# A change to a kernel

A Trainium2 kernel in raw Bass. Each change is traced through the code before it is run; then its result is given, and at the end why.

## The inputs

From the reference program:

~~~python
kernel_name = 'mk_recurrent_d2_jaxref_r8_8e7c6c'
~~~

The reference program's inputs, by name, type and shape:

~~~text
L0_attn_x: float32 [1, 2048, 128]
L0_attn_Wq: float32 [128, 128]
L0_attn_bq: float32 [128]
L0_attn_Wk: float32 [128, 128]
L0_attn_bk: float32 [128]
L0_attn_Wv: float32 [128, 128]
L0_attn_bv: float32 [128]
L0_ffn_Wqkv: float32 [384, 128]
L0_ffn_bqkv: float32 [384]
L0_ffn_Wo: float32 [128, 128]
L0_ffn_bo: float32 [128]
L0_ffn_g1: float32 [128]
L0_ffn_be1: float32 [128]
L0_ffn_g2: float32 [128]
L0_ffn_be2: float32 [128]
L0_ffn_Wg: float32 [8, 128]
L0_ffn_W1: float32 [8, 128, 512]
L0_ffn_b1: float32 [8, 512]
L0_ffn_W2: float32 [8, 512, 128]
L0_ffn_b2: float32 [8, 128]
L1_attn_W_qkv: float32 [128, 384]
L1_attn_W_out: float32 [128, 128]
L1_ffn_g1: float32 [128]
L1_ffn_g2: float32 [128]
L1_ffn_Wq: float32 [128, 128]
L1_ffn_Wkc: float32 [32, 128]
L1_ffn_Wvc: float32 [32, 128]
L1_ffn_Wo: float32 [128, 128]
L1_ffn_Wr: float32 [8, 128]
L1_ffn_expert_bias: float32 [8]
L1_ffn_sW1: float32 [128, 128]
L1_ffn_sW2: float32 [128, 128]
L1_ffn_sW3: float32 [128, 128]
L1_ffn_eW1: float32 [8, 128, 128]
L1_ffn_eW2: float32 [8, 128, 128]
L1_ffn_eW3: float32 [8, 128, 128]
~~~

## The kernel

This version passes the check below. Parts that the changes do not touch are left out, as marked.

~~~python
from contextlib import ExitStack
import concourse.bass as bass
from concourse import mybir
P = 128
T = 2048
NT = T // P
D = 128
F32 = mybir.dt.float32
F32R = mybir.dt.float32r
BF16 = mybir.dt.bfloat16
I32 = mybir.dt.int32
U32 = mybir.dt.uint32
ALU = mybir.AluOpType
ACT = mybir.ActivationFunctionType
AX = mybir.AxisListType
# ... lines 16 to 22 left out
CS = 64
NC = T // CS
H1 = 16
D1 = D // H1
VZ = 6 * D1
GC = NC // 4
HG = 4
# ... lines 30 to 32 left out
HM = 4
DM = D // HM
SCM = float(DM) ** -0.5
R_ROWS = 3 * DM
M_ROWS = R_ROWS + 2
# ... lines 38 to 46 left out
MU = HM * T // 512
MAX_START = 9
# ... lines 49 to 59 left out
TG = 4
NG = NT // TG
# ... lines 62 to 66 left out
    def take(self, *shape):
        words = 1
        for d in shape:
            words *= d
        assert self.at + words <= self.size, (self.at, words, self.size)
        a = self.tensor[:, self.at:self.at + words]
        self.at += words
        names = "abcd"[:len(shape)]
        if len(shape) == 1:
            return a
        return a.rearrange(f"p ({' '.join(names)}) -> p {' '.join(names)}", **dict(zip(names, shape)))
class Link:
    def __init__(self, engine, sem):
        self.engine, self.sem, self.n = engine, sem, 0
# ... lines 81 to 88 left out
def at(a, i):
# ... lines 90 to 93 left out
    return one.rearrange(f"p o {names} -> p (o {names.split()[0]}) {' '.join(names.split()[1:])}")
def over_tiles(engine, tile, ahead):
    tile(0, 0, first=True, more=ahead < NT)
    tile(1, 1)
    with engine.Fori(1, NT // 2 - 1) as j:
        for parity in range(2):
            tile(j * 2 + parity, parity)
    tile(NT - 2, 0, more=ahead < 2)
# ... lines 102 to 109 stand in the diff
    return [p for p, tiles in enumerate(PIECES) if t in tiles][0]
def rounds_at(slot):
    return [r for r in range(NR) if slot == ROUND_SLOT[r]]
def cuts(sizes):
    at, found = 0, []
    for n in sizes:
        found.append((at, at + n))
        at += n
    return found
def bass_recurrent_two_layers(nc, A, out):
    with ExitStack() as ctx:
        def sb(name, shape, dt=F32):
            return ctx.enter_context(nc.sbuf_tensor(name, shape, dt))
        def sem(name):
            return ctx.enter_context(nc.semaphore(name))
        ps = ctx.enter_context(nc.psum_tensor("ps", [P, 8, 512], F32))
        slots_in = nc.dram_tensor("slots_in", [WINDOWS * P, D], F32, kind="Internal").ap()
        slots_out = nc.dram_tensor("slots_out", [WINDOWS * P, D], F32, kind="Internal").ap()
        chunk_sums = nc.dram_tensor("chunk_sums", [NC, 2 * D], F32, kind="Internal").ap()
        region = Region(sb("region", [P, REGION]), REGION)
        x = sb("x", [P, NT, D])
        xn = sb("xn", [P, NT, D])
        xnT = sb("xnT", [P, T])
# ... lines 133 to 147 left out
        ident = sb("ident", [P, P])
        ones = sb("ones", [P, P])
        before = sb("before", [P, P])
# ... lines 151 to 153 left out
        mask4 = sb("mask4", [P, HG])
# ... lines 155 to 196 left out
        wq1, wk1, wv1, wout1, wmq, wmo, wr = (wl1[:, a:b] for a, b in cuts([D, D, D, D, D + 2 * DM, D, E1]))
# ... lines 198 to 207 left out
        sm = region.take(2, H1, CS)
        p1T = region.take(H1 // 2, P)
# ... lines 210 to 213 left out
        k4 = region.take(2, GC, HG, CS)
        xsum = region.take(NC)
        xcum = region.take(NC)
# ... lines 217 to 222 stand in the diff
        crossT = region.take(T)
        qtile2 = region.take(2, HM, M_ROWS)
        o1T = y[:, :, :].rearrange("p t d -> p (t d)")
        region.reset()
        om = region.take(NT, D)
        sp = region.take(SUM_RING, HM * P)
        mxp = region.take(HM, MU // HM)
        negm = region.take(HM)
        oT = region.take(HM * P)
# ... lines 232 to 236 left out
        qm, qr = qmr[:, 0:2, :], qmr[:, 2:4, :]
        kr = sb("kr", [P, T], F32R)
# ... lines 239 to 255 left out
        s_x = [sem(f"s_x{g}") for g in range(NG)]
# ... lines 257 to 270 left out
        o_done = sem("o_done"); og_ready = sem("og_ready"); og_stored = sem("og_stored")
        gathered = [sem(f"gathered{g}") for g in range(NG)]
        s_out = sem("s_out"); fin_ready = sem("fin_ready")
# ... lines 274 to 280 stand in the diff
        qk_ready = sem("qk_ready"); cv_ready = sem("cv_ready"); o1_ready = sem("o1_ready")
        nx_ready = sem("nx_ready"); wmq_ready = sem("wmq_ready"); rstdq_ready = sem("rstdq_ready"); q_high_ready = sem("q_high_ready"); q_low_ready = sem("q_low_ready")
        mx_filled = sem("mx_filled"); mx_read = sem("mx_read"); m_turned = sem("m_turned")
        tile_ready = sem("tile_ready"); q_turned = sem("q_turned"); qm_ready = sem("qm_ready")
# ... lines 285 to 300 left out
        def bank(n):
            return ps[:, n, :]
# ... lines 303 to 310 left out
        after = {EARLY + 1: [("added", 0), ("added", 1)],
                 EARLY + 2: [("added", 2), ("added", 3), ("scaled", 0), ("scaled", 1)],
                 EARLY + 3: [("inputs", 0), ("inputs", 1), ("scaled", 2), ("scaled", 3)],
                 EARLY + 4: [("inputs", 2), ("inputs", 3), ("gate", 0), ("gate", 1), ("gate", 2), ("gate", 3)],
                 EARLY + 5: [("gated", 0), ("gated", 1), ("gated", 2), ("xn1", 0), ("xn1", 1), ("xn1", 2)],
                 EARLY + 6: [("gated", 3), ("xn1", 3)]}
        late_order = [("scores", EARLY)]
        for i in range(EARLY, NT):
            if i + 1 < NT:
                late_order.append(("scores", i + 1))
            late_order.append(("values", i))
            late_order += after.get(i, [])
        attention_fill = {stage: NG + n for n, stage in enumerate(
            b for b in early_order + late_order if b[0] in ("values", "mha", "turn_y", "logits", "ranks"))}
        D_FILLS = dict(zip(
            ("xnT", "attention", "omT", "mo", "nx2T", "lg1"),
# ... lines 327 to 353 stand in the diff
            drained_before[b] = drained_by[fills[n - 1]] if n else 0
            drained_by[b] = drained_before[b] + drains[b[0]]
        tokens = lambda g: slice(512 * g, 512 * (g + 1))
        slot_of = lambda m: 4 * (m // 2 % 2) + 2 * (m // 4) + m % 2
        rows = lambda r, n: r.unsqueeze(1).broadcast_to([P, n, D])
        block = ctx.enter_context(nc.Block())
        @block.sync
        def _(sp):
# ... lines 362 to 368 left out
            sp.dma_start(slots_in.rearrange("(w p) d -> p w d", p=P),
                         zeros[:, :].unsqueeze(1).broadcast_to([P, WINDOWS, D])).then_inc(s_zeroed, 16)
# ... lines 371 to 374 left out
            sp.dma_start(wl1[:, :], A["wl1"]).then_inc(s_w1, 16)
            sp.dma_start(rows1[:, :], A["rows1"].partition_broadcast(P)).then_inc(s_w1, 16)
            sp.dma_start(rg1_col[:, :], A["g1c"]).then_inc(s_w1, 16)
            sp.dma_start(e13[:, :, :], A["e13"]).then_inc(s_w1, 16)
            sp.dma_start(e2[:, :, :], A["e2"]).then_inc(s_w1, 16)
# ... lines 380 to 398 left out
        def _(pool):
# ... lines 400 to 418 left out
            pool.sem_inc(s_const, 1)
            def inverse_deviation(n, g, eps):
                r = each_group[g]
                pool.wait_ge(var_ready[n], TG * (g + 1))
# ... lines 423 to 425 left out
                else:
                    link(pool.tensor_tensor(rstd[:, r], vare[:, r], mhalf[:, r], ALU.pow))
                    link(pool.tensor_tensor(shift[:, r], mv[:, r, 0], rstd[:, r], ALU.mult))
                    pool.tensor_scalar(shift[:, r], shift[:, r], -1.0, None, ALU.mult).then_inc(rstd_ready[n], 1)
            def inverse_root(n, g, eps):
                r = each_group[g]
                pool.wait_ge(var_ready[n], TG * (g + 1))
# ... lines 433 to 439 left out
            for g, r in enumerate(each_group):
                pool.wait_ge(xn_ready, TG * (g + 1))
                pool.tensor_tensor(y[:, r, :], xn[:, r, :], rows(bo_row, TG), ALU.add).then_inc(y0_ready, 1)
# ... lines 443 to 470 left out
            pool.sem_inc(mask_ready, 1)
# ... lines 472 to 487 left out
            for g in range(NG):
                inverse_deviation(3, g, 1e-5)
            pool.wait_ge(rstd_ready[3], NG)
            link(pool.tensor_tensor(msq[:, :], mv[:, :, 1], rstd[:, :], ALU.mult))
            link(pool.tensor_tensor(msq[:, :], msq[:, :], rstd[:, :], ALU.mult))
            link(pool.tensor_scalar(msq[:, :], msq[:, :], 1e-6, None, ALU.add))
            pool.tensor_tensor(rstdq[:, :], msq[:, :], mhalf[:, :], ALU.pow).then_inc(rstdq_ready, 1)
            pool.wait_ge(s_w1, 80)
            pool.tensor_scalar(wmq, wmq, rg1_col[:, 0:1], None, ALU.mult).then_inc(wmq_ready, 1)
# ... lines 497 to 502 stand in the diff
                pool.wait_ge(high_ready, g + 1)
                pool.tensor_copy(ka[:, r, 2 * DM:3 * DM], ka[:, r, 0:DM]).then_inc(ka_ready, 1)
                pool.tensor_tensor(ka[:, r, DM:2 * DM].bitcast(F32R), kv, ka[:, r, 0:DM], ALU.subtract).then_inc(ka_ready, 1)
            def cross_product(g):
                pool.wait_ge(f_drained, max(drained_by["cum", 0], drained_by["q1", g]))
                if g >= 2:
                    pool.wait_ge(f_filled, fill_of["cross", g - 2] + 1)
                pool.tensor_tensor(qk[:, g % 2, :].rearrange("p (c s) -> p c s", s=CS),
                                   q1T[:, tokens(g)].rearrange("p (c s) -> p c s", s=CS),
                                   cums[:, 0, GC * g:GC * (g + 1)].unsqueeze(2).broadcast_to([P, GC, CS]), ALU.mult).then_inc(qk_ready, 1)
            def expert_halves(n):
                for e in range(3 * n, 3 * n + 3):
                    pool.wait_ge(eh_ready, e + 1)
                    pool.tensor_tensor(el[e], e13[:, e, :], eh[e].bitcast(F32), ALU.subtract).then_inc(el_ready, 1)
            def cross_added(g):
# ... lines 518 to 524 stand in the diff
            def whole_sum(i, p, first):
                tiles = PIECES[p]
                o = sp[:, p % SUM_RING, :]
                held = lambda t: pm[:, t // 2 % HELD, t % 2 * HM * P:(t % 2 + 1) * HM * P]
# ... lines 529 to 550 left out
        def _(dve):
# ... lines 552 to 558 left out
            def normalise(n, g, src, dst, ready=None):
                dve.wait_ge(var_ready[n], TG * (g + 1))
# ... lines 561 to 573 left out
            for g in range(NG + 2):
# ... lines 575 to 579 left out
                if g - 2 >= 0:
                    drain(D_FILLS["xnT"] + g - 2, xnT[:, 512 * (g - 2):512 * (g - 1)])
# ... lines 582 to 590 left out
            def norm(g):
                r = each_group[g]
                dve.wait_ge(yn_ready, TG * (g + 1))
                link(dve.tensor_tensor(y[:, r, :], y[:, r, :], rows(g1_row, TG), ALU.mult))
                dve.tensor_tensor(y[:, r, :], y[:, r, :], rows(be1_row, TG), ALU.add).then_inc(y_ready, TG)
            def router(_):
# ... lines 597 to 605 left out
                dve.tensor_tensor(onehot[:, :, :].rearrange("p e t -> p t e"), down_e[:, :, :],
                                  best[:, :].unsqueeze(2).broadcast_to([P, NT, E0]), ALU.is_equal).then_inc(onehot_ready, 1)
            def places(_):
# ... lines 609 to 616 left out
                dve.sem_inc(d_drained, 1)
# ... lines 618 to 630 left out
            def row_max(i):
# ... lines 632 to 636 left out
                dve.tensor_scalar(nmax[:, i:i + 1], rmax[:, i:i + 1], -float(D) ** -0.5, None, ALU.mult).then_inc(nmax_ready, 1)
            def attention_out(i):
# ... lines 639 to 642 left out
                dve.scalar_tensor_tensor(out=s0[:, i, :], in0=bank(k % 2)[:, 0:D], scalar=rinv[:, i:i + 1], in1=bv_row,
                                         op0=ALU.mult, op1=ALU.add).then_inc(d_drained, 1)
            turned_y = lambda g: drain(attention_fill["turn_y", g], yT[:, 512 * g:512 * (g + 1)])
            steps = dict(scores=row_max, values=attention_out, mha=residual, norm=norm, turn_y=turned_y, logits=router, ranks=places)
# ... lines 647 to 676 left out
            def experts_added(g):
                r = each_group[g]
                dve.wait_ge(gathered[g], 16 * TG)
                link(dve.tensor_tensor(moe[:, r, :], y[:, r, :], moe[:, r, :], ALU.add))
                variances(2, g, moe)
            def gate_inputs(g):
                r = each_group[g]
                dve.wait_ge(zn_ready, TG * (g + 1))
                link(dve.tensor_tensor(moe[:, r, :], moe[:, r, :], rows(g2_row, TG), ALU.mult))
                dve.tensor_tensor(moe[:, r, :], moe[:, r, :], rows(be2_row, TG), ALU.add).then_inc(z_ready, 1)
            def gated(g):
                r = each_group[g]
                dve.wait_ge(g_ready, g + 1)
                dve.wait_ge(d_drained, attention_fill["values", TG * g + TG - 1] + 1)
                link(dve.tensor_tensor(moe[:, r, :], moe[:, r, :], s0[:, r, :], ALU.mult))
                dve.tensor_tensor(x[:, r, :], x[:, r, :], moe[:, r, :], ALU.add).then_inc(x1_ready, 1)
                dve.wait_ge(x1_ready, g + 1)
                variances(3, g, x)
            steps = dict(scores=row_max, values=attention_out, added=experts_added, inputs=gate_inputs, gated=gated)
# ... lines 696 to 698 left out
            def drain1(stage, g, dst, src):
                dve.wait_ge(f_filled, fill_of[stage, g] + 1)
                return dve.tensor_copy(dst, src)
            def turned1(g):
                drain1("turn1", g, xnT[:, tokens(g)], bank(1)).then_inc(f_drained, 1)
            def queries1(g):
                drain1("q1", g, q1T[:, tokens(g)], bank(1)).then_inc(f_drained, 1)
            def values1(g):
                if g >= 2:
                    dve.wait_ge(pv_done, TG * (g - 1))
                else:
                    dve.wait_ge(zeros_ready, 1)
                drain1("v1", g, vz[CS:P, g % 2, :, :].rearrange("p n (x h d) -> p n x h d", x=3, h=2)[:, :, 0:3:2, 1, :],
                       bank(1)[CS:P, :].rearrange("p (n e d) -> p n e d", e=2, d=D1)).then_inc(f_drained, 1)
            def high_keys(g):
                r = each_group[g]
                dve.wait_ge(f_drained, drained_by["qkv", 2 * g + 1])
                dve.tensor_copy(ka[:, r, 0:DM].bitcast(F32R), qkv[:, r, D:D + DM]).then_inc(high_ready, 1)
            def keys_turned(g):
                drain1("kaT", g, kr[0:M_ROWS, tokens(g)], bank(1)[0:M_ROWS, :]).then_inc(f_drained, 1)
            def chunk_sums(_):
                dve.wait_ge(f_drained, drained_by["turn1", 3])
# ... lines 721 to 723 left out
                dve.tensor_tensor(xcum[:, :], xcum[:, :], xsum[:, :], ALU.subtract).then_inc(xsum_ready, 1)
            def cumulated(_):
                dve.wait_ge(f_filled, fill_of["cum", 0] + 1)
                link.mark(dve.tensor_copy(cums[:, 0, :], bank(1)[:, 0:NC]))
                link(dve.tensor_scalar(cums[:, 1, :], bank(1)[:, NC:2 * NC], 0.25, None, ALU.mult))
                dve.sem_inc(f_drained, 1)
            def cross_weighted(g):
                dve.wait_ge(f_drained, drained_by["cross", g])
                c_ = crossT[:, tokens(g)].rearrange("p (c s) -> p c s", s=CS)
# ... lines 733 to 747 stand in the diff
                    return
                parts = bank(0).rearrange("p (k c) -> p k c", k=2)
                dve.wait_ge(pv_done, i + 1)
# ... lines 751 to 766 stand in the diff
                dve.wait_ge(tile_ready, i + 1)
                dve.tensor_reduce(negm[:, :], mxp[:, :, :], AX.X, ALU.max, negate=True).then_inc(m_step, 1)
                dve.wait_ge(m_step, i * MSTEPS + 1)
                dve.tensor_copy(high.bitcast(F32R), negm[:, :]).then_inc(m_step, 1)
                dve.wait_ge(m_step, i * MSTEPS + 2)
                dve.tensor_tensor(low.bitcast(F32R), negm[:, :], high, ALU.subtract).then_inc(m_step, 1)
            def last_sum(i):
                dve.wait_ge(round_done, i * NR + NR - SUM_RING)
                dve.wait_ge(p_whole, i * PAIRS + PAIRS)
                dve.tensor_tensor(sp[:, (NR - 1) % SUM_RING, :], pm[:, (PAIRS - 1) % HELD, 0:HM * P],
                                  pm[:, (PAIRS - 1) % HELD, HM * P:2 * HM * P], ALU.add).then_inc(last_sum_ready, 1)
            OSTEPS = 3
            def shared_out(i):
                dve.wait_ge(o_turned, i + 1)
                o4 = bank(7).rearrange("p (h c) -> p h c", h=HM)
                parts = o4[:, :, 0:PARTS * DM].rearrange("p h (g d) -> p h d g", g=PARTS)
                dve.reciprocal(rsm[:, :], o4[:, :, PARTS * DM]).then_inc(om_read, 1)
                dve.tensor_reduce(ol[:, :, :], parts, AX.X, ALU.add).then_inc(om_read, 1)
                dve.wait_ge(om_read, OSTEPS * i + 2)
                dst = at(om, i).rearrange("p (h d) -> p h d", h=HM)
                dve.tensor_tensor(dst, ol[:, :, :], rsm[:, :].unsqueeze(2).broadcast_to([P, HM, DM]), ALU.mult).then_inc(om_read, 1)
            def query_tile(i, parity):
                q = at(qkv, i)[:, 0:D].rearrange("p (h d) -> p h d", h=HM)
# ... lines 790 to 809 stand in the diff
                        last_sum(i - 1)
                    if t == OUT_SLOT and not first:
                        shared_out(i - 1)
# ... lines 813 to 816 left out
            for g in range(4):
                drain(D_FILLS["omT"] + g, xnT[:, 512 * g:512 * (g + 1)])
            nx2 = om
            for g in range(NG + 1):
# ... lines 821 to 828 left out
                if g >= 1:
                    dve.wait_ge(rstd_ready[4], g)
                    for t in range(TG * (g - 1), TG * g):
                        dve.scalar_tensor_tensor(out=nx2[:, t, :], in0=xn[:, t, :], scalar=rstd[:, t:t + 1], in1=rg2_row,
                                                 op0=ALU.mult, op1=ALU.mult).then_inc(nx_ready, 1)
            for g in range(4):
                drain(D_FILLS["nx2T"] + g, xnT[:, 512 * g:512 * (g + 1)])
            k = D_FILLS["lg1"]
            dve.wait_ge(d_filled, k + 1)
            dve.tensor_tensor(lg1[:, :, :], bank(k % 2)[:, 0:NT * E1].rearrange("p (t e) -> p t e", t=NT),
                              eb_row.unsqueeze(1).broadcast_to([P, NT, E1]), ALU.add).then_inc(d_drained, 1)
# ... lines 840 to 868 left out
            def expert_rows(j, e):
# ... lines 870 to 873 left out
                dve.tensor_tensor(h1T[:, e % 2, :], sg[:, e % 2, :], bank(2 * (e % 2) + 1), ALU.mult).then_inc(h1T_ready, 1)
            def add_expert(j, e):
# ... lines 876 to 878 left out
                for t in range(q_):
# ... lines 880 to 883 left out
                    dve.scalar_tensor_tensor(out=a_, in0=bank(4 + e % 2)[:, t * P:(t + 1) * P], scalar=c_, in1=a_,
                                             op0=ALU.mult, op1=ALU.add).then_inc(e_read, 1)
            def finish(j):
                some = slice(j * (CH // P), (j + 1) * (CH // P)) if isinstance(j, int) else bass.ds(j * (CH // P), CH // P)
                dve.wait_ge(g1_ready, j + 1)
                dve.tensor_tensor(y[:, some, :], y[:, some, :], s0[:, some, :], ALU.mult).then_inc(prod_ready, 1)
                dve.wait_ge(prod_ready, j + 1)
                dve.tensor_tensor(y[:, some, :], y[:, some, :], x[:, some, :], ALU.add).then_inc(fin_ready, 1)
            def mixture(j):
# ... lines 893 to 900 left out
                dve.sem_inc(acc_ready, 1)
# ... lines 902 to 906 left out
        def _(act):
# ... lines 908 to 910 left out
            def projected(n):
                for g in range(4):
                    k = A_FILLS["proj"] + 4 * n + g
                    act.wait_ge(a_filled, k + 1)
                    if n < 3:
                        act.activation(dst[n][:, 512 * g:512 * (g + 1)], bank(2 + k % 2), ACT.Identity,
                                       bias=cols0[:, n:n + 1], scale=1.0).then_inc(a_drained, 1)
                    else:
                        act.activation(v[:, 4 * g:4 * g + 4, :].rearrange("p t d -> p (t d)"), bank(2 + k % 2),
                                       ACT.Copy).then_inc(a_drained, 1)
            def normalise(n, g, src, dst, ready):
                act.wait_ge(rstd_ready[n], g + 1)
                for t in range(TG * g, TG * (g + 1)):
                    act.activation(dst[:, t, :], src[:, t, :], ACT.Identity, bias=shift[:, t:t + 1],
                                   scale=rstd[:, t:t + 1]).then_inc(ready, 1)
# ... lines 926 to 942 left out
            def turned(i, blocks):
                for b in blocks:
# ... lines 945 to 947 left out
                    act.activation(probT[:, k % 2, 0:n], bank(2 + k % 2)[:, 0:n], ACT.Copy).then_inc(a_drained, 1)
                    turn[0] += 1
            waiting = []
            def score(i):
                waiting.append(i)
# ... lines 953 to 960 left out
            steps = dict(scores=score, values=value)
# ... lines 962 to 964 left out
            with act.Fori(0, GROUPS) as i:
                for b in range(GROUP):
                    act.wait_ge(h_done, i * GROUP + b + 1)
                    act.activation(hb[:, b, :], bank(2 + b), ACT.Copy).then_inc(hb_ready, 1)
# ... lines 969 to 973 left out
            steps = dict(scores=score, values=value, gate=gate,
                         scaled=lambda g: normalise(2, g, moe, moe, zn_ready),
                         xn1=lambda g: normalise(3, g, x, xn, xn_ready))
            for stage, i in late_order:
# ... lines 978 to 991 stand in the diff
                    act.wait_ge(pv_done, TG * (g - 1))
                else:
                    act.wait_ge(zeros_ready, 1)
                act.activation(vz[0:CS, g % 2, :, :].rearrange("p n (x h d) -> p n x h d", x=3, h=2)[:, :, 0:3:2, 0, :],
                               bank(1)[0:CS, :].rearrange("p (n e d) -> p n e d", e=2, d=D1), ACT.Copy).then_inc(f_drained, 1)
            def projected1(u):
                W3 = D + 2 * DM
                act.wait_ge(rstdq_ready, 1)
                act.wait_ge(f_filled, fill_of["qkv", u] + 1)
                for n in range(2):
                    ins = act.activation(qkv[:, 2 * u + n, :], bank(1)[:, W3 * n:W3 * (n + 1)], ACT.Copy,
                                         scale=rstdq[:, 2 * u + n:2 * u + n + 1])
                ins.then_inc(f_drained, 1)
            def expert_halves(n):
                for e in range(3 * n, 3 * n + 3):
                    act.activation(eh[e], e13[:, e, :], ACT.Copy).then_inc(eh_ready, 1)
            def cross(g):
                act.wait_ge(f_filled, fill_of["cross", g] + 1)
                act.activation(crossT[:, tokens(g)], bank(1), ACT.Tanh, scale=0.5 * SC1).then_inc(f_drained, 1)
            def chunk_exponents(i):
                act.wait_ge(s_read, i + 1)
                act.activation(sm[:, i % 2, :, :], sm[:, i % 2, :, :], ACT.Exp, scale=SC1).then_inc(p_ready, 1)
            def chunk_turned(i):
                act.wait_ge(p_turned, i + 1)
                if i >= 1:
                    act.wait_ge(pv_done, i)
# ... lines 1018 to 1029 stand in the diff
                    act.wait_ge(mx_filled, (i - 1) * MU)
                act.activation(qm[0:R_ROWS, parity, :], bank(7)[0:R_ROWS, :], ACT.Copy).then_inc(qm_ready, 1)
            def maxima(i, parity):
                act.wait_ge(m_turned, i + 1)
                act.activation(qr[0:M_ROWS, parity, :], bank(7)[0:M_ROWS, :], ACT.Copy).then_inc(mr_ready, 1)
            def probabilities(i, k, first):
# ... lines 1036 to 1048 left out
                act.activation(pm[:, k % HELD, :], ps[:, b:b + 2, :].rearrange("p b c -> p (b c)"), ACT.Exp, scale=SCM).then_inc(p_whole, 1)
            def sums(i):
                act.wait_ge(round_done, i * NR + NR)
                if not isinstance(i, int) or i > 0:
                    act.wait_ge(o_turned, i)
                act.activation(oT[:, :], bank(6), ACT.Copy).then_inc(oT_ready, 1)
            def query_tile(i, parity, first=False):
                if not first:
                    act.wait_ge(m_turned, i - 1)
# ... lines 1058 to 1068 stand in the diff
                    query_tile(i + 2, parity)
                for k in range(PAIRS):
                    if k == SUM_PAIR and not first:
                        sums(i - 1)
                    if k == QUERY_SLOT // 2 and still(i, 2):
                        queries(i + 2, parity)
                    probabilities(i, k, first)
                    if k == TURN_SLOT // 2 and more:
                        maxima(i + 1, 1 - parity)
            over_tiles(act, shared_tile, 1)
            sums(NT - 1)
            for g in range(4):
                k = A_FILLS["s1"] + g
                act.wait_ge(a_filled, k + 1)
                act.activation(s0[:, 4 * g:4 * g + 4, :].rearrange("p t d -> p (t d)"), bank(2 + k % 2), ACT.Copy).then_inc(a_drained, 1)
            for j in range(NCH):
                act.wait_ge(d_drained, D_FILLS["nx2T"] + j + 1)
                act.activation(xh[:, CH * j:CH * (j + 1)], xnT[:, CH * j:CH * (j + 1)], ACT.Copy).then_inc(xh_ready, 1)
# ... lines 1087 to 1108 left out
        def _(pe):
# ... lines 1110 to 1129 left out
            for g in range(4):
                pe.wait_ge(d_drained, D_FILLS["xnT"] + g + 1)
                pe.matmul(a_fill(g), W["vf"], xnT[:, 512 * g:512 * (g + 1)], start=True, stop=True).then_inc(a_filled, 1)
            def project(_):
                for n, w in ((4, W["k"]), (8, W["q"])):
                    for g in range(4):
                        pe.matmul(a_fill(n + g), w, xnT[:, 512 * g:512 * (g + 1)], start=True, stop=True).then_inc(a_filled, 1)
# ... lines 1137 to 1147 left out
            def turn_y(g):
                o = d_fill(attention_fill["turn_y", g])
                pe.wait_ge(y_ready, TG * (g + 1))
# ... lines 1151 to 1153 left out
            def logits(_):
                o = d_fill(attention_fill["logits", 0])
                pe.wait_ge(d_drained, attention_fill["turn_y", NG - 1] + 1)
# ... lines 1157 to 1204 left out
            steps = dict(scores=scores, values=values, mha=mha, project=project, turn_y=turn_y, logits=logits, ranks=ranks)
# ... lines 1206 to 1257 left out
            pe.wait_ge(s_w1, 80)
# ... lines 1259 to 1261 left out
            pe.wait_ge(mask_ready, 1)
            def fill(stage, g):
                pe.wait_ge(f_drained, drained_before[stage, g])
                return bank(1)
            def turn_next(g):
                o = fill("turn1", g)
                for t in range(TG):
                    pe.wait_ge(xn_ready, NT + TG * g + t + 1)
# ... lines 1270 to 1275 stand in the diff
            def values1(g):
                o = fill("v1", g)
                heads = wv1.rearrange("p (m h d) -> p m h d", h=2, d=D1)
                for c in range(GC):
                    for h in range(2):
                        ins = pe.matmul(o[CS * h:CS * (h + 1), CS * c:CS * (c + 1)], xnT[:, CS * (GC * g + c):CS * (GC * g + c + 1)],
                                        heads[:, :, h, :], start=True, stop=True)
                ins.then_inc(f_filled, 1)
            def project1(u):
# ... lines 1285 to 1289 left out
                ins.then_inc(f_filled, 1)
            def turn_keys(g):
# ... lines 1292 to 1295 left out
                ins.then_inc(f_filled, 1)
            def cumulate(_):
                o = fill("cum", 0)
                pe.wait_ge(xsum_ready, 1)
                pe.matmul(o[:, 0:NC], wk1, xcum[:, :], start=True, stop=True)
                pe.matmul(o[:, NC:2 * NC], wv1, xcum[:, :], start=True, stop=True).then_inc(f_filled, 1)
            def cross(g):
                o = fill("cross", g)
                pe.wait_ge(qk_ready, g + 1)
# ... lines 1305 to 1311 stand in the diff
                    pe.matmul(bank(4 + 2 * p + b).rearrange("p (h s) -> p h s", s=CS), ident_b[:, :],
                              amask_b[:, :].unsqueeze(1).broadcast_to([P, H1 // 2, CS]), start=True, stop=False, skip_group_check=True)
                n = HG * CS
                for k in range(2):
                    for b in range(2):
                        r = slice(32 * (2 * k + b), 32 * (2 * k + b + 1))
                        for c in range(2):
                            ins = pe.matmul(ps[CS * c:CS * (c + 1), 4 + 2 * p + b, n * k:n * (k + 1)],
                                            q1T[r, P * i + CS * c:P * i + CS * (c + 1)],
                                            k4[r, g % 2, 2 * (i % TG) + c, :, :].rearrange("p h s -> p (h s)"),
                                            start=False, stop=True, skip_group_check=True)
                    if k == 0:
                        ins.then_inc(half_done, 1)
                        pe.wait_ge(half_done, i + 1)
                ins.then_inc(s_done, 1)
            def chunk_turn(i):
                pe.wait_ge(p_ready, i + 1)
                if i >= 1:
                    pe.wait_ge(pT_ready, i)
# ... lines 1331 to 1334 left out
            def chunk_weigh(i):
                g, o = i // TG, bank(0)
                pe.wait_ge(pT_ready, i + 1)
                pe.wait_ge(f_drained, drained_by["v1", g])
                if i >= 2:
                    pe.wait_ge(n_ready, i // 2)
                for c in range(2):
                    for e in range(2):
                        for j in range(4):
                            at_ = P * (i % 2) + CS * c
                            pe.matmul(o[32 * j:32 * (j + 1), at_:at_ + CS],
                                      vz[:, g % 2, 4 * (2 * (i % TG) + c) + j, 2 * D1 * e:2 * D1 * (e + 2)],
                                      p1T[:, slot_of(2 * j + e), CS * c:CS * (c + 1)], start=(e == 0), stop=(e == 1),
                                      skip_group_check=True)
                for e in range(2):
                    for j in range(4):
                        at_ = P * (2 + i % 2)
# ... lines 1352 to 1365 stand in the diff
                    for t in range(4 * g, 4 * g + 4):
                        if ready is not None:
                            pe.wait_ge(ready, first + t + 1)
                        ins = pe.transpose(o[:, P * (t % 4):P * (t % 4 + 1)], src[:, t, :], ident[:, :])
                    ins.then_inc(d_filled, 1)
            def turn_queries(i, parity, first=False):
                pe.wait_ge(tile_ready, i + 1)
                pe.wait_ge(q_low_ready, i + 1)
                if not first:
                    pe.wait_ge(mr_ready, i - 1)
                for h in range(HM):
                    ins = pe.transpose(bank(7)[0:R_ROWS, P * h:P * (h + 1)], qtile2[:, parity, h, 0:R_ROWS], ident[:, :])
                ins.then_inc(q_turned, 1)
            def turn_maxima(i, parity):
                pe.wait_ge(m_step, 3 * i + 3)
                if not isinstance(i, int) or i > 1:
                    pe.wait_ge(om_read, 3 * (i - 1))
                else:
                    pe.wait_ge(qm_ready, 2 + i)
                for h in range(HM):
                    ins = pe.transpose(bank(7)[0:M_ROWS, P * h:P * (h + 1)], qtile2[:, parity, h, :], ident[:, :])
# ... lines 1387 to 1397 stand in the diff
                    pe.wait_ge(mr_ready, i + 1)
                k = t // 2
                if t % 2 == 0 and not (first and k < 2):
                    pe.wait_ge(p_whole, i * PAIRS + k - 1)
                ins = pe.matmul(bank(2 + t % 4), kr[0:M_ROWS, t * P:(t + 1) * P], qr[0:M_ROWS, parity, :],
# ... lines 1403 to 1420 left out
            def turn_rows(i):
                pe.wait_ge(oT_ready, i + 1)
                if isinstance(i, int) and i == NT - 1:
                    pe.wait_ge(om_read, 3 * (NT - 1))
                pe.wait_ge(qm_ready, min(i + 4, NT) if isinstance(i, int) else i + 4)
# ... lines 1426 to 1445 stand in the diff
                        turn_queries(i + 2, parity, first)
                    if t == TURN_SLOT and more:
                        turn_maxima(i + 1, 1 - parity)
# ... lines 1449 to 1546 left out
~~~

## The check

Each version is built for the chip and then run in the instruction-level simulator with its race detector on. The run must end, and the outputs must be finite and agree with the reference within bounds. A version can fail by a data race, a semaphore race, a deadlock, NaN or inf, wrong values, a read of memory that it has not written, or a refusal by the build. The simulator fills memory that was never written with NaN and refuses most reads of bytes that still belong to an earlier tile. The race detector takes semaphore waits and drains, with what follows from them, as order. Queue order serves between TensorE's matmuls and transposes, except in the row-tile case below; on another engine it does not order a compute instruction's write after an earlier compute instruction's read, whatever the distance. It also counts as data races, when nothing orders them, two engines on one PSUM bank and 32-partition quadrant, reads included; two matmuls from different row tiles of one tiling mode into one bank and quadrant; and two Pool instructions in which different Q7 cores both read or both write the same 16 partitions, the cores being counted from each operand's start partition. A wait on an engine's compute instruction covers its earlier compute instructions. Most reads of SBUF or PSUM bytes last written under another tensor's name are refused, padding included.

## Change 1, to the kernel above

~~~diff
--- before.py
+++ after.py
@@ -102,8 +102,11 @@
     tile(NT - 1, 1, more=False)
 def still(i, ahead):
     return not isinstance(i, int) or i + ahead < NT
-def maximum_at(i, t):
-    return (i + 2, t - MAX_START) if t >= MAX_START else (i + 1, t + NT - MAX_START)
+def maxima_at(i, t):
+    if isinstance(i, int) and i == 0 and t < MAX_START:
+        early = NT - MAX_START
+        return [(1, u) for u in ((2 * t, 2 * t + 1) if t < early else (t + early,))]
+    return [(i + 2, t - MAX_START) if t >= MAX_START else (i + 1, t + NT - MAX_START)]
 def round_of(t):
     return [r for r, tiles in enumerate(ROUNDS) if t in tiles][0]
 def piece_of(t):
@@ -217,6 +220,7 @@
         cums = region.take(2, NC)
         mx1 = region.take(2, H1)
         rden = region.take(2 * P)
+        kraw = region.take(512)
         region.reset(16384)
         qkv = region.take(NT, D + 2 * DM)
         ka = region.take(NT, M_ROWS)
@@ -274,7 +278,7 @@
         s_w1 = sem("s_w1")
         zn_ready = sem("zn_ready"); z_ready = sem("z_ready"); g_ready = sem("g_ready"); x1_ready = sem("x1_ready")
         xsum_ready = sem("xsum_ready"); mask_ready = sem("mask_ready"); zeros_ready = sem("zeros_ready")
-        f_filled = sem("f_filled"); f_drained = sem("f_drained")
+        k0_filled = sem("k0_filled"); k4_ready = sem("k4_ready"); f_filled = sem("f_filled"); f_drained = sem("f_drained")
         s_done = sem("s_done"); half_done = sem("half_done"); s_read = sem("s_read"); mx1_ready = sem("mx1_ready")
         p_ready = sem("p_ready"); p_turned = sem("p_turned"); pT_ready = sem("pT_ready"); pv_done = sem("pv_done")
         rden_ready = sem("rden_ready"); n_ready = sem("n_ready"); high_ready = sem("high_ready"); ka_ready = sem("ka_ready")
@@ -327,27 +331,39 @@
             (a for a, _ in cuts([4, len(attention_fill), 4, 4, 4, 1]))))
         A_FILLS = dict(zip(("proj", "turn", "s1"),
                            (a for a, _ in cuts([16, sum(i // 4 + 1 for i in range(NT)), 4]))))
-        beside = {0: [("turn1", 1)], 1: [("k1", 1), ("q1", 1)], 2: [("v1", 1), ("turn1", 2)],
-                  3: [("turn1", 3), ("qkv", 0), ("qkv", 1)], 4: [("k1", 2), ("q1", 2), ("split", 0), ("xsum", 0)],
+        beside = {0: [("turn1", 1)], 1: [("k1", 1), ("q1", 1), ("expand", 1)], 2: [("v1", 1), ("turn1", 2)],
+                  3: [("turn1", 3), ("qkv", 0), ("qkv", 1)], 4: [("k1", 2), ("q1", 2), ("expand", 2), ("split", 0), ("xsum", 0)],
                   5: [("qkv", 2), ("qkv", 3)], 6: [("v1", 2), ("kaT", 0), ("split", 1)], 7: [("qkv", 4), ("qkv", 5)],
-                  8: [("k1", 3), ("q1", 3), ("cum", 0), ("split", 2)], 9: [("kaT", 1), ("qkv", 6), ("halves", 0)],
+                  8: [("k1", 3), ("q1", 3), ("expand", 3), ("cum", 0), ("split", 2)], 9: [("kaT", 1), ("qkv", 6), ("halves", 0)],
                   10: [("v1", 3), ("qkv", 7), ("halves", 1)], 11: [("kaT", 2), ("cross", 0), ("split", 3), ("halves", 2)],
-                  12: [("kaT", 3), ("cross", 1), ("weighted", 0)], 13: [("cross", 2), ("weighted", 1), ("added1", 0)],
-                  14: [("cross", 3), ("weighted", 2), ("added1", 1)], 15: [("weighted", 3), ("added1", 2)]}
+                  12: [("kaT", 3), ("cross", 1), ("weighted", 0), ("query_tile", 0), ("query_tile", 1)],
+                  13: [("cross", 2), ("query", 0), ("weighted", 1), ("added1", 0)],
+                  14: [("cross", 3), ("query", 1), ("weighted", 2), ("added1", 1)], 15: [("weighted", 3), ("added1", 2)]}
         chunk_order = [("turn1", 0), ("k1", 0), ("q1", 0), ("v1", 0)]
         for i in range(NT + 2):
             more = beside.get(i, [])
             if i < NT:
                 chunk_order.append(("chunk_scores", i))
             chunk_order += more[0:1]
+            if i < NT:
+                chunk_order.append(("chunk_max", i))
             if i >= 2:
                 chunk_order.append(("chunk_weigh", i - 2))
+            if i == NT:
+                chunk_order += [("max0", u) for u in range(4, 8)]
             chunk_order += more[1:2]
+            if i < NT:
+                chunk_order.append(("chunk_difference", i))
+            if i >= 2:
+                chunk_order.append(("chunk_out", i - 2))
             if 1 <= i <= NT:
                 chunk_order.append(("chunk_turn", i - 1))
             chunk_order += more[2:]
-        drains = dict(turn1=1, k1=1, q1=1, v1=2, qkv=1, kaT=1, cum=1, cross=1)
-        fills = [b for b in chunk_order if b[0] in drains]
+            if i >= NT - 1:
+                first = 0 if i == NT - 1 else 8 if i == NT else 12
+                chunk_order += [("max0", u) for u in range(first, first + 4)]
+        drains = dict(turn1=1, k1=1, q1=1, v1=2, qkv=1, kaT=1, cum=1, cross=1, query=1)
+        fills = [b for b in chunk_order if b[0] in drains and b != ("k1", 0)]
         fill_of = {b: n for n, b in enumerate(fills)}
         drained_before, drained_by = {}, {}
         for n, b in enumerate(fills):
@@ -497,6 +513,14 @@
             pool.memset(vz[:, :, :, :], 0.0).then_inc(zeros_ready, 1)
             pool.wait_ge(x1_ready, NG)
             link(pool.memset(ka[:, :, R_ROWS:M_ROWS], 1.0))
+            def expand_keys(g):
+                pool.wait_ge(f_drained, drained_by["k1", g])
+                if g >= 2:
+                    pool.wait_ge(s_done, TG * (g - 1))
+                for h in range(HG):
+                    ins = pool.tensor_scalar(k4[:, g % 2, :, h, :], kraw[:, :].rearrange("p (c s) -> p c s", s=CS), mask4[:, h:h + 1],
+                                             None, ALU.mult)
+                ins.then_inc(k4_ready, 1)
             def split_keys(g):
                 r = each_group[g]
                 kv = qkv[:, r, D:D + DM]
@@ -518,7 +542,7 @@
                 pool.wait_ge(cv_ready, g + 1)
                 pool.wait_ge(n_ready, 2 * g + 2)
                 pool.tensor_tensor(o1T[:, tokens(g)], o1T[:, tokens(g)], crossT[:, tokens(g)], ALU.add).then_inc(o1_ready, 1)
-            steps = dict(split=split_keys, cross=cross_product, halves=expert_halves, added1=cross_added)
+            steps = dict(expand=expand_keys, split=split_keys, cross=cross_product, halves=expert_halves, added1=cross_added)
             for stage, i in chunk_order:
                 if stage in steps:
                     steps[stage](i)
@@ -733,15 +757,17 @@
                 dve.scalar_tensor_tensor(out=c_, in0=c_, scalar=1.0,
                                          in1=cums[:, 1, GC * g:GC * (g + 1)].unsqueeze(2).broadcast_to([P, GC, CS]),
                                          op0=ALU.add, op1=ALU.mult).then_inc(cv_ready, 1)
-            def chunk_scores(i):
+            def scores_of1(i):
                 b = 4 + 2 * (i % 2)
-                s_ = ps[:, b:b + 2, :].rearrange("p b (h s) -> p (b h) s", s=CS)
+                return ps[:, b:b + 2, :].rearrange("p b (h s) -> p (b h) s", s=CS)
+            def chunk_max(i):
                 dve.wait_ge(s_done, i + 1)
-                dve.tensor_reduce(mx1[:, i % 2, :], s_, AX.X, ALU.max).then_inc(mx1_ready, 1)
+                dve.tensor_reduce(mx1[:, i % 2, :], scores_of1(i), AX.X, ALU.max).then_inc(mx1_ready, 1)
+            def chunk_difference(i):
                 dve.wait_ge(mx1_ready, i + 1)
                 if i >= 2:
                     dve.wait_ge(p_turned, i - 1)
-                dve.tensor_tensor(sm[:, i % 2, :, :], s_, mx1[:, i % 2, :].unsqueeze(2).broadcast_to([P, H1, CS]),
+                dve.tensor_tensor(sm[:, i % 2, :, :], scores_of1(i), mx1[:, i % 2, :].unsqueeze(2).broadcast_to([P, H1, CS]),
                                   ALU.subtract).then_inc(s_read, 1)
             def chunk_out(i):
                 if i % 2 == 0:
@@ -751,16 +777,11 @@
                 dve.reciprocal(rden[:, :], parts[:, 1, :]).then_inc(rden_ready, 1)
                 dve.wait_ge(rden_ready, (i + 1) // 2)
                 dve.tensor_tensor(o1T[:, (i - 1) * P:(i + 1) * P], parts[:, 0, :], rden[:, :], ALU.mult).then_inc(n_ready, 1)
-            dve.wait_ge(x1_ready, NG)
-            steps = dict(turn1=turned1, q1=queries1, v1=values1, split=high_keys, kaT=keys_turned, xsum=chunk_sums, cum=cumulated,
-                         weighted=cross_weighted, chunk_scores=chunk_scores, chunk_weigh=chunk_out)
-            for stage, i in chunk_order:
-                if stage in steps:
-                    steps[stage](i)
             MSTEPS = 3
             def maximum(i, u):
                 dve.wait_ge(mx_filled, i * MU + u + 1)
-                dve.tensor_reduce(mxp[:, u // HM, u % HM:u % HM + 1], bank(u % 2), AX.X, ALU.max).then_inc(mx_read, 1)
+                b = 4 + u % 2 if isinstance(i, int) and i == 0 else u % 2
+                dve.tensor_reduce(mxp[:, u // HM, u % HM:u % HM + 1], bank(b), AX.X, ALU.max).then_inc(mx_read, 1)
             def cut_maximum(i, parity):
                 high, low = (qtile2[:, parity, :, R_ROWS + n] for n in range(2))
                 dve.wait_ge(mx_read, i * MU + MU)
@@ -790,20 +811,21 @@
                 dve.wait_ge(q_high_ready, i + 1)
                 dve.tensor_tensor(qtile2[:, parity, :, 2 * DM:3 * DM].bitcast(F32R), q, qtile2[:, parity, :, 0:DM],
                                   ALU.subtract).then_inc(q_low_ready, 1)
-            query_tile(0, 0)
-            query_tile(1, 1)
-            for u in range(MU):
-                maximum(0, u)
+            dve.wait_ge(x1_ready, NG)
+            steps = dict(turn1=turned1, q1=queries1, v1=values1, split=high_keys, kaT=keys_turned, xsum=chunk_sums, cum=cumulated,
+                         weighted=cross_weighted, chunk_max=chunk_max, chunk_difference=chunk_difference, chunk_out=chunk_out,
+                         query_tile=lambda i: query_tile(i, i % 2), max0=lambda u: maximum(0, u))
+            for stage, i in chunk_order:
+                if stage in steps:
+                    steps[stage](i)
             cut_maximum(0, 0)
-            for u in range(NT - MAX_START):
-                maximum(1, u)
             def shared_tile(i, parity, first=False, more=True):
                 for t in range(NT):
-                    n, u = maximum_at(i, t)
-                    if still(n, 0):
-                        maximum(n, u)
-                        if u == MU - 1:
-                            cut_maximum(n, 1 - parity)
+                    for n, u in maxima_at(i, t):
+                        if still(n, 0):
+                            maximum(n, u)
+                            if u == MU - 1:
+                                cut_maximum(n, 1 - parity)
                     if t == 0 and still(i, 2):
                         query_tile(i + 2, parity)
                     if t == 1 and not first:
@@ -978,14 +1000,18 @@
                 if stage in steps:
                     steps[stage](i)
             def keys1(g):
-                act.wait_ge(mask_ready, 1)
+                if g == 0:
+                    act.wait_ge(mask_ready, 1)
+                    act.wait_ge(k0_filled, 1)
+                    for h in range(HG):
+                        ins = act.activation(k4[:, 0, :, h, :], bank(2).rearrange("p (c s) -> p c s", s=CS), ACT.Copy,
+                                             scale=mask4[:, h:h + 1])
+                    ins.then_inc(k4_ready, 1)
+                    return
                 act.wait_ge(f_filled, fill_of["k1", g] + 1)
                 if g >= 2:
-                    act.wait_ge(s_done, TG * (g - 1))
-                for h in range(HG):
-                    ins = act.activation(k4[:, g % 2, :, h, :], bank(1).rearrange("p (c s) -> p c s", s=CS), ACT.Copy,
-                                         scale=mask4[:, h:h + 1])
-                ins.then_inc(f_drained, 1)
+                    act.wait_ge(k4_ready, g)
+                act.activation(kraw[:, :], bank(1), ACT.Copy).then_inc(f_drained, 1)
             def values1(g):
                 act.wait_ge(f_filled, fill_of["v1", g] + 1)
                 if g >= 2:
@@ -1018,12 +1044,6 @@
                 act.activation(p1T[:, :, :], ps[:, 2:4, :].rearrange("p b (n c) -> p (b n) c", c=P), ACT.Copy).then_inc(pT_ready, 1)
                 if i + 1 < NT:
                     chunk_exponents(i + 1)
-            act.wait_ge(s_w1, 80)
-            steps = dict(k1=keys1, v1=values1, qkv=projected1, halves=expert_halves, cross=cross,
-                         chunk_scores=lambda i: chunk_exponents(0) if i == 0 else None, chunk_turn=chunk_turned)
-            for stage, i in chunk_order:
-                if stage in steps:
-                    steps[stage](i)
             def queries(i, parity, first=False):
                 act.wait_ge(q_turned, i + 1)
                 if not first:
@@ -1058,11 +1078,18 @@
                 q = at(qkv, i)[:, 0:D].rearrange("p (h d) -> p h d", h=HM)
                 act.activation(qtile2[:, parity, :, 0:DM].bitcast(F32R), q, ACT.Copy).then_inc(q_high_ready, 1)
                 act.activation(qtile2[:, parity, :, DM:2 * DM].bitcast(F32R), q, ACT.Copy).then_inc(tile_ready, 1)
-            act.wait_ge(f_drained, drained_by["qkv", 7])
-            query_tile(0, 0, first=True)
-            query_tile(1, 1, first=True)
-            queries(0, 0, first=True)
-            queries(1, 1, first=True)
+            def first_queries(i):
+                act.wait_ge(f_filled, fill_of["query", i] + 1)
+                act.activation(qm[0:R_ROWS, i, :], bank(1)[0:R_ROWS, :], ACT.Copy).then_inc(f_drained, 1)
+            act.wait_ge(s_w1, 80)
+            steps = dict(k1=keys1, v1=values1, qkv=projected1, halves=expert_halves, cross=cross, query=first_queries,
+                         query_tile=lambda i: query_tile(i, i, first=True),
+                         chunk_scores=lambda i: chunk_exponents(0) if i == 0 else None, chunk_turn=chunk_turned)
+            for stage, i in chunk_order:
+                if stage in steps:
+                    steps[stage](i)
+            act.wait_ge(f_drained, drained_by["query", 1])
+            act.sem_inc(qm_ready, 2)
             maxima(0, 0)
             def shared_tile(i, parity, first=False, more=True):
                 if still(i, 2):
@@ -1270,6 +1297,10 @@
                     ins = pe.transpose(o[:, P * t:P * (t + 1)], xn[:, TG * g + t, :], ident[:, :])
                 ins.then_inc(f_filled, 1)
             def keys1(g):
+                if g == 0:
+                    pe.wait_ge(f_drained, drained_by["turn1", 0])
+                    pe.matmul(bank(2), wk1, xnT[:, tokens(0)], start=True, stop=True).then_inc(k0_filled, 1)
+                    return
                 pe.matmul(fill("k1", g), wk1, xnT[:, tokens(g)], start=True, stop=True).then_inc(f_filled, 1)
             def queries1(g):
                 pe.matmul(fill("q1", g), wq1, xnT[:, tokens(g)], start=True, stop=True).then_inc(f_filled, 1)
@@ -1305,7 +1336,8 @@
                 pe.matmul(o, head_blocks[:, :], qk[:, g % 2, :], start=True, stop=True).then_inc(f_filled, 1)
             def chunk_scores(i):
                 g, p = i // TG, i % 2
-                pe.wait_ge(f_drained, max(drained_by["k1", g], drained_by["q1", g]))
+                pe.wait_ge(f_drained, drained_by["q1", g])
+                pe.wait_ge(k4_ready, g + 1)
                 if i >= 2:
                     pe.wait_ge(s_read, i - 1)
                 for b in range(2):
@@ -1352,14 +1384,6 @@
                         ins = pe.matmul(o[32 * j:32 * (j + 1), at_:at_ + P], pair_ones[:, 2 * D1 * e:2 * D1 * (e + 2)],
                                         p1T[:, slot_of(2 * j + e), :], start=(e == 0), stop=(e == 1), skip_group_check=True)
                 ins.then_inc(pv_done, 1)
-            steps = dict(turn1=turn_next, k1=keys1, q1=queries1, v1=values1, qkv=project1, kaT=turn_keys, cum=cumulate, cross=cross,
-                         chunk_scores=chunk_scores, chunk_turn=chunk_turn, chunk_weigh=chunk_weigh)
-            for stage, i in chunk_order:
-                if stage in steps:
-                    steps[stage](i)
-            pe.wait_ge(n_ready, NT // 2)
-            pe.wait_ge(s_read, NT)
-            pe.wait_ge(f_drained, drained_by[fills[-1]])
             def turn1(k0, src, ready, first):
                 for g in range(4):
                     o = d_fill(k0 + g)
@@ -1387,11 +1411,11 @@
                 ins.then_inc(m_turned, 1)
             def maximum(i, u, parity, first=False):
                 h, c = u // HM, u % HM * 512
-                if u == 0:
+                if u == 0 and not first:
                     pe.wait_ge(qm_ready, i + 1)
                 if not (first and u < 2):
                     pe.wait_ge(mx_read, i * MU + u - 1)
-                pe.matmul(bank(u % 2), qm[0:R_ROWS, parity, h * P:(h + 1) * P], kr[0:R_ROWS, c:c + 512],
+                pe.matmul(bank(4 + u % 2 if first else u % 2), qm[0:R_ROWS, parity, h * P:(h + 1) * P], kr[0:R_ROWS, c:c + 512],
                           start=True, stop=True).then_inc(mx_filled, 1)
             def scores_t(i, t, parity, first):
                 if t == 0:
@@ -1426,20 +1450,36 @@
                 for h in range(HM):
                     ins = pe.transpose(bank(7)[:, h * P:(h + 1) * P], oT[:, h * P:(h + 1) * P], ident[:, :])
                 ins.then_inc(o_turned, 1)
-            turn_queries(0, 0, first=True)
-            pe.wait_ge(qm_ready, 1)
-            turn_queries(1, 1, first=True)
-            for u in range(MU):
+            def first_queries(i):
+                o = fill("query", i)
+                pe.wait_ge(tile_ready, i + 1)
+                pe.wait_ge(q_low_ready, i + 1)
+                for h in range(HM):
+                    ins = pe.transpose(o[0:R_ROWS, P * h:P * (h + 1)], qtile2[:, i, h, 0:R_ROWS], ident[:, :])
+                ins.then_inc(f_filled, 1)
+            def first_maximum(u):
+                if u == 0:
+                    pe.wait_ge(f_drained, max(drained_by["kaT", 3], drained_by["query", 0]))
+                    pe.wait_ge(s_read, NT - 1)
                 maximum(0, u, 0, first=True)
+            steps = dict(turn1=turn_next, k1=keys1, q1=queries1, v1=values1, qkv=project1, kaT=turn_keys, cum=cumulate, cross=cross,
+                         query=first_queries, max0=first_maximum,
+                         chunk_scores=chunk_scores, chunk_turn=chunk_turn, chunk_weigh=chunk_weigh)
+            for stage, i in chunk_order:
+                if stage in steps:
+                    steps[stage](i)
+            pe.wait_ge(s_read, NT)
+            pe.wait_ge(f_drained, drained_by[fills[-1]])
             turn_maxima(0, 0)
-            for u in range(NT - MAX_START):
-                maximum(1, u, 1)
+            pe.wait_ge(pT_ready, NT)
+            pe.wait_ge(mx_read, MU)
+            pe.wait_ge(n_ready, NT // 2)
             def shared_tile(i, parity, first=False, more=True):
                 for t in range(NT):
                     scores_t(i, t, parity, first)
-                    n, u = maximum_at(i, t)
-                    if still(n, 0):
-                        maximum(n, u, parity if t >= MAX_START else 1 - parity)
+                    for n, u in maxima_at(i, t):
+                        if still(n, 0):
+                            maximum(n, u, parity if t >= MAX_START else 1 - parity)
                     if t == ROWS_SLOT and not first:
                         turn_rows(i - 1)
                     if t == QUERY_SLOT and still(i, 2):
~~~

### Trace

1. Hunks in order.
- `maxima_at` replaces `maximum_at`; tile 0 gets pairs of maxima for tile 1.
- `kraw = region.take(512)` is new, before `region.reset(16384)`.
- Semaphores `k0_filled`, `k4_ready` are new.
- `beside`/`chunk_order`: adds `expand`, `query_tile`, `query`, `max0`; splits the DVE chunk work into `chunk_max`, `chunk_difference`, `chunk_out`; drops `("k1", 0)` from `fills`.
- Pool: `expand_keys` writes `k4` from `kraw`.
- DVE: `maximum(0,u)` reads banks 4/5; the tail moves into the order.
- ACT: `keys1(0)` reads bank 2, later ones write `kraw`; `first_queries`; `sem_inc(qm_ready, 2)`.
- PE: `keys1(0)` into bank 2, `first_queries` through bank 1, `first_maximum` into banks 4/5; the closing waits are regrouped.

2. `maxima_at`, with NT=16, MAX_START=9, early=7. Tile 0: t=0..6 gives u=0..13, t=7 gives 14, t=8 gives 15. t=9..15 gives (2, 0..6). Tile 1: t=0..8 gives (2, 7..15), then t=9 gives (3,0). Every u appears once. The cut for tile 1 still falls at t=8, as with t+7 before, so the position relative to TURN_SLOT is unchanged.

3. Key group 0. PE waits `f_drained >= drained_by["turn1", 0]` = 1, so `xnT` tokens 0 are there, then writes bank 2. The last of ACT's earlier reads of bank 2 are layer-0 `turned` blocks, whose `probT` results PE consumes in `values(15)`; those value waits are in left-out lines. ACT waits `k0_filled` 1 and writes `k4` slot 0, then `k4_ready`=1. The next PE write to bank 2 is `chunk_turn(0)`, behind p_ready, hence s_done, hence `pe.wait_ge(k4_ready, g + 1)`. Closed. `q1,0` fill waits for 1, since `k1,0` is absent from `fills`; no printed line looks up `drained_by["k1", 0]` any more.

4. Key groups 1..3. ACT writes `kraw`, f_drained; Pool waits `drained_by["k1", g]`. Is `kraw` overwritten too early? `keys1(2)` waits k4_ready 2 and `keys1(3)` waits 3, which are expand(1) and expand(2). Slot reuse: expand(2) waits s_done 4 (chunks 0..3 read slot 0), expand(3) waits 8 (chunks 4..7 read slot 1). PE chunk 4 needs k4_ready 2, chunk 8 needs 3, chunk 12 needs 4; the Pool entries stand at i=1, 4, 8, so none waits on a later thing. k4_ready has two engines: expand(1) follows ACT's `kraw` write, which follows ACT's `k4` write, so the increments are ordered. The four Pool instructions write disjoint h and start at partition 0; the last carries the increment. All operands are SBUF, as Pool needs; `mask4` is ready by `mask_ready`.

5. DVE split. `chunk_max(i)` overwrites `mx1[i%2]` read by difference(i-2): s_done i+1 came after PE waited s_read i-1. `sm` keeps `p_turned, i - 1`. `rden` in chunk_out(i): pv_done i+1 follows PE's wait n_ready i//2. Closed.

6. Early query tiles. The wait `drained_by["qkv", 7]` is removed from ACT, which now reads `qkv` tiles 0,1 at i=12. Queue order alone does not make a same-engine read-after-write safe. ACT does `cross(1)` just before, waiting `f_filled` for cross 1; PE issued that fill after `drained_before`, which includes qkv 7 (i=10). Ordered. DVE waits q_high_ready. PE `first_queries(0)` at i=13 waits tile_ready 1, q_low_ready 1, and bank 1 drained from cross 2. ACT at i=13 runs cross 2, then query 0; same order on both sides. Query 1 at i=14 is `fills[-1]`.

7. `max0` placement: u=0..3 at end of i=15, 4..7 after weigh(14), 8..11 at end of i=16, 12..15 at i=17; 16 in all, MU=16. Banks: chunk 14 has 4,5 and chunk 15 has 6,7. `pe.wait_ge(s_read, NT - 1)`=15 means difference(14) has read 4,5. `qm` 0 and all of `kr` are covered by `max(drained_by["kaT", 3], drained_by["query", 0])`. From u=2 PE waits mx_read u-1, so the same bank was read. DVE and PE walk the same list; i=16 PE turn(15) needs p_ready 16 from ACT, which needs difference(15) at i=15. No cycle. chunk_out(15) waits pv_done 16, from weigh(15) ahead of u=12.

8. `mxp` is in the third region layout from offset 0: om 2048, sp 512·SUM_RING, then mxp. It is now written while chunk buffers live. sm is 0..2048, p1T 2048..3072; what follows until `k4` is left out. With SUM_RING >= 2 mxp starts at 3072 or above, past p1T. If it lands in q1T, k4 or qk, their last PE reads (chunk_scores(15), cross(3)) precede the first max matmul, so `mx_filled` covers them. If it lands in `vz` at 3072, slot 0 (1536 words, to 4608 by the indices used) was last read by chunk 11; only slot 1 is still wanted by chunks 14, 15. SUM_RING 2, 3 or 4 gives 3072, 3584, 4096: slot 0. Its value and the layout are not printed, so a risk remains.

9. `kraw` space: printed takes before 16384 are 2048+1024+4096+64+64+32+256+512 = 8096. vz, q1T and qk, if they are here, would add 3072+2048+1024, giving 14240. The total cannot be formed from printed lines; `take` checks only against REGION, so an overlap with `qkv` would be silent. No printed line shows one.

10. The join. ACT waits f_drained of query 1, then adds 2 to qm_ready; that meets turn_maxima(0)'s `qm_ready, 2 + i` and maximum(1,0)'s 2. Later increments are ACT's own queries(2..). PE waits s_read 16 before writing bank 7, pT_ready 16 for banks 2,3, mx_read 16 for banks 4,5, n_ready 8 for bank 0, the last f_drained for bank 1. The removed waits all reappear before their bank is used. `cut_maximum(0,0)` waits mx_read 16; its reduce of `mxp` is waited on through m_step before maximum(1,0) rewrites it.

11. Tile 0. PE u=0 waits mx_read 15, u=1 16, u=3 18; DVE has done u=0,1 at t=0 without needing anything later. `query_tile(2)` on ACT waits m_turned 1. ACT `queries(2)` waits mx_filled 16, already there. `turn_maxima(1)` waits m_step 6 and qm_ready 3, as before. No cycle found.

12. Names: every function used in each `steps` dict is defined above it. `kraw` and `k4` have writers before readers. Two extra semaphores are few.

13. Weighing: no fault follows from the printed lines. The riskiest access is DVE's early write of `mxp` over the chunk layout, closed for most placements by `mx_filled` following chunk_scores(15); the unseen offsets of `vz` and the room for `kraw` are what remain. The expectation is a pass, with a data race through region overlap as the main alternative.

Verdict before the run: it passes the check (chance of passing: 77 in 100).

### Result

The version deadlocked.

~~~text
DeadlockException: Deadlock detected!
simulate(): machine quiescent with 43 timeline(s) still parked — deadlock:
  core 0 I-102: parked on SemWait { wait: SyncWait { sync_type: semaphore, id: 153, ant_name: Some("fin_ready"), wait_mode: sem_ge_imm, wait_value: Some(1), wait_reg: None }, receive_overhead_ns: 0 }
  core 0 I-2033: parked on SemWait { wait: SyncWait { sync_type: semaphore, id: 186, ant_name: Some("mx_filled"), wait_mode: sem_ge_imm, wait_value: Some(32), wait_reg: None }, receive_overhead_ns: 7 }
  core 0 I-3594: parked on SemWait { wait: SyncWait { sync_type: semaphore, id: 190, ant_name: Some("q_turned"), wait_mode: sem_ge_imm, wait_value: Some(3), wait_reg: None }, receive_overhead_ns: 4 }
  core 0 I-484: parked on SemWait { wait: SyncWait { sync_type: semaphore, id: 199, ant_name: Some("p_whole"), wait_mode: sem_ge_imm, wait_value: Some(3), wait_reg: None }, receive_overhead_ns: 35 }
  core 0 I-6365: parked on SemWait { wait: SyncWait { sync_type: semaphore, id: 199, ant_name: Some("p_whole"), wait_mode: sem_ge_imm, wait_value: Some(3), wait_reg: None }, receive_overhead_ns: 29 }
[cut]
~~~

## Trying a fix

The printed part of the cut message has a wait for `q_turned` 3: ACT's `queries(2, 0)`, from `act.wait_ge(q_turned, i + 1)`. The change moved query tiles 0 and 1 to PE's `first_queries`, whose transposes end in `ins.then_inc(f_filled, 1)`, and removed both early `turn_queries` calls. `turn_queries(2, ...)` thus brings `q_turned` only to 1. ACT stops, likely after two pairs, so `p_whole` stays below 3. PE's `scores_t(0, 8)` has k = 4 and waits for 0 + 4 - 1 = 3; DVE's `maximum(1, 15)` waits for `mx_filled` 16 + 15 + 1 = 32. `fin_ready` 1 is downstream. A repair can supply the two missing counts. `qm_ready` already gets its two from `act.sem_inc(qm_ready, 2)`; the same on PE keeps every absolute wait valid.

~~~diff
--- before.py
+++ after.py
@@ -1471,4 +1471,5 @@
             pe.wait_ge(s_read, NT)
             pe.wait_ge(f_drained, drained_by[fills[-1]])
+            pe.sem_inc(q_turned, 2)
             turn_maxima(0, 0)
             pe.wait_ge(pT_ready, NT)
~~~

The two counts come before `turn_queries(2, ...)` on PE, so its increment makes 3 and tile i then makes i + 1, up to 16. ACT can read bank 7 only after that transpose. Other moved counters, such as `tile_ready`, `q_low_ready`, `mx_read` and `qm_ready`, keep their totals. What remains is a fault hidden by the deadlock, chiefly `mxp` or `kraw` over an unseen region offset. That risk is moderate, and a pass is expected. Chance of passing: 85 in 100.

The patched version passed the check.

The patched version ran to its end, so two more counts on `q_turned` are enough; it was not run on a chip. This cures the fault: the wait of `queries(2, ...)` is reached again, and no overlap or part of the change is given up. The line that sets `QUERY_SLOT` is left out, so the forecast's "likely after two pairs" cannot be recounted from the printed lines; the cure does not rest on it. The pass also shows no race over `mxp` or `kraw` in the simulator. The forecast's "ACT can read bank 7 only after that transpose" holds for `queries(2, ...)`; `maxima(0, 0)` reads bank 7 earlier, behind `m_turned`.

## Why change 1 failed

A wait for an absolute count needs its own semaphore to be raised to at least that count, whatever other semaphore the replacing code raises. In the kernel before the change, `turn_queries(0, 0, first=True)` and `turn_queries(1, 1, first=True)` gave `q_turned` its first two counts, so tile i's own transpose made i + 1. The rule comes from the code's counts and the message. A chip would hang too (not run), since the Trainium skill's page on debugging hangs names an unsatisfiable semaphore wait as a usual cause.

The trace in hindsight. Step 11 went wrong by what it left out. "ACT `queries(2)` waits mx_filled 16, already there" is true of that wait, but it is the second wait of `queries`; the step skipped the first, `act.wait_ge(q_turned, i + 1)`, which stands as context in the diff. It then closed with "No cycle found" and accepted `qm_ready` 3 for `turn_maxima(1)`, although that third count comes only from the blocked `queries(2)`.

Step 10 saw that `act.sem_inc(qm_ready, 2)` meets the waits on `qm_ready`, but never asked the same of the other semaphore that the removed calls raised; the patched version adds that twin on PE. Its "The removed waits all reappear" covers waits, not increments. Step 1 noted the new `first_queries` without its change of semaphore. Setting the last line of `turn_queries` beside that of `first_queries` would have shown it. Step 12 checked names, the writers of `kraw` and `k4` and the number of semaphores, not their counts, and step 13 put the remaining risk in region overlap, where the run of the patched version found nothing. Its "no fault follows from the printed lines" is false: the wait in `queries`, the last lines of `turn_queries` and `first_queries`, and the two removed calls are all printed.

To carry over. When the first trips of a counted pipeline move to another helper, list every increment the removed calls made as well as their waits, and recompute each later absolute threshold on those semaphores. A compensating `sem_inc` on one of them is a cue to check the others.
